# Attention layer with convolutional projections and a block-quantised linear feed-forward stage

A Trainium2 kernel in raw Bass, and a series of changes to it. Each change is traced through the code, then its result is given.

The kernel runs in four stages, and inside each one the engines work in parallel and are ordered by counted semaphores. The first folds convolution and projection weights into `m_t` and builds `side_bias`; the second projects queries, keys, values and two gates in chunks of 512 positions. The third runs 32 attention iterations, each for four heads and 512 queries: over 16 key tiles the tensor engine computes scores (`st`), the scalar engine exponentiates them into slots of `e` (`exps`), and the tensor engine multiplies by the values (`pv`), while segment items find the row maxima of later query blocks. The fourth normalises each of eight chunks, quantises the result, applies a linear layer and normalises again. PSUM banks and SBUF slots are handed on through counts such as `e_ready`, `pv_done`, `t_evac` and `out_ready`.

## The inputs

The reference program's inputs, by name, type and shape:

~~~text
L0_attn_x: float32 [2, 2048, 256]
L0_attn_Wq_w: float32 [256, 256]
L0_attn_Wq_b: float32 [256]
L0_attn_Wk_w: float32 [256, 256]
L0_attn_Wk_b: float32 [256]
L0_attn_Wv_w: float32 [256, 256]
L0_attn_Wv_b: float32 [256]
L0_attn_convq_w: float32 [256, 256, 3]
L0_attn_convq_b: float32 [256]
L0_attn_convk_w: float32 [256, 256, 3]
L0_attn_convk_b: float32 [256]
L0_attn_qproj_w: float32 [256, 512]
L0_attn_qproj_b: float32 [256]
L0_attn_kproj_w: float32 [256, 512]
L0_attn_kproj_b: float32 [256]
L0_attn_tau1_w: float32 [512, 1, 3]
L0_attn_tau1_b: float32 [512]
L0_attn_tau2_w: float32 [16, 512, 1]
L0_attn_tau2_b: float32 [16]
L0_attn_del1_w: float32 [512, 1, 3]
L0_attn_del1_b: float32 [512]
L0_attn_del2_w: float32 [16, 512, 1]
L0_attn_del2_b: float32 [16]
L0_attn_out_w: float32 [256, 256]
L0_attn_out_b: float32 [256]
L0_ffn_weight: float32 [256, 256]
L0_ffn_bias: float32 [256]
L0_ffn_delta_w: float32 [256, 8]
L0_ffn_delta_act: float32 [1]
~~~

## The kernel

This version passes the check below. Parts that the changes do not touch are left out, as marked.

~~~python
from contextlib import ExitStack
import concourse.bass as bass
from concourse import mybir
F32 = mybir.dt.float32
BF16 = mybir.dt.bfloat16
I32 = mybir.dt.int32
ALU = mybir.AluOpType
ACT = mybir.ActivationFunctionType
AX = mybir.AxisListType
P = 128
NB, L, D = 2, 2048, 256
H, DK = 16, 16
CT = D // P
TAPS = 3
LP = L + TAPS - 1
CH = 512
NQ = L // CH
NCHUNK = NB * NQ
TT = CH // P
HG = 4
NG = NB * H // HG
NIT = NG * NQ
KT = L // P
TERMS = 6
ROW_AUG = TERMS * DK
ROW_MAX = ROW_AUG + 3
K_S = ROW_MAX
K_ST = ROW_MAX + 3
Q_PARTS = (0, 0, 0, 1, 1, 2)
K_PARTS = (0, 1, 2, 0, 1, 0)
VW = DK + 1
BLOCK = 32
NBLK = D // BLOCK
EPS = 1e-5
TINY = 1e-30
LN2 = 0.6931471805599453
EXPONENT = 0x7F800000
GROUP_DMAS = 2 * TERMS + 1
def chain(eng, sem, base=0):
    count = [0]
    def link(instruction):
        count[0] += 1
        instruction.then_inc(sem, 1)
        eng.wait_ge(sem, base + count[0])
    link.count = count
    return link
def quantise(nc, link, v, x, n, work, scratch, small, factor):
    p2, sc, rs = small
    blocks = lambda t: t.rearrange("p n (k e) -> p (n k) e", e=BLOCK)
    wide = lambda t: t.unsqueeze(2).broadcast_to([P, n * NBLK, BLOCK])
    link(nc.vector.tensor_reduce(p2, blocks(x), AX.X, ALU.max, apply_absolute_value=True))
    link(nc.vector.tensor_scalar(p2, p2, TINY, None, ALU.max))
    link(nc.vector.tensor_scalar(p2.bitcast(I32), p2.bitcast(I32), EXPONENT, None, ALU.bitwise_and))
    if factor.shape[-1] == 1:
        link(nc.vector.tensor_scalar(sc, p2, 0.25, factor, ALU.mult, ALU.mult))
    else:
        link(nc.vector.scalar_tensor_tensor(sc, p2, 0.25, factor, ALU.mult, ALU.mult))
    link(nc.vector.reciprocal(rs, sc))
    link(nc.vector.tensor_tensor(blocks(work), blocks(x), wide(rs), ALU.mult))
    link(nc.vector.tensor_scalar(work, work, 6.0, -6.0, ALU.min, ALU.max))
    link(nc.vector.tensor_scalar(scratch.bitcast(I32), work.bitcast(I32), EXPONENT, None, ALU.bitwise_and))
    link(nc.vector.tensor_scalar(scratch, scratch, 1.0, 0.75 * 2.0**23, ALU.max, ALU.mult))
    link(nc.vector.tensor_tensor(work, work, scratch, ALU.add))
    link(nc.vector.tensor_tensor(work, work, scratch, ALU.subtract))
    return nc.vector.tensor_tensor(blocks(v), blocks(work), wide(sc), ALU.mult)
def layer_kernel(nc, t, out):
    dram = lambda name, shape, dt: nc.dram_tensor(name, shape, dt, kind="Internal").ap()
# ... lines 68 to 73 left out
    with ExitStack() as top:
        def sb(ctx, name, shape, dt=F32):
            return ctx.enter_context(nc.sbuf_tensor(name, shape, dt))
        def sem(name):
            return top.enter_context(nc.semaphore(name))
        ps = top.enter_context(nc.psum_tensor("ps", [P, 8, CH], F32))
# ... lines 80 to 117 left out
        N_X, N_DW = CT + 2, 8
        with ExitStack() as s1:
# ... lines 120 to 130 left out
            N_W = 3
            with nc.Block() as block:
                @block.sync
                def _(sp):
                    for s, side in enumerate("qk"):
                        sp.dma_start(conv[:, s], t[f"conv{side}"].rearrange("(a p) t c -> p a t c", p=P)).then_inc(w_loaded[s], 16)
                        sp.dma_start(proj[:, s], t[f"proj{side}"].rearrange("(a p) o -> p a o", p=P)).then_inc(w_loaded[s], 16)
                        sp.dma_start(w_in[:, s], t[f"w{side}"].rearrange("(a p) i -> p a i", p=P)).then_inc(w_loaded[s], 16)
                    sp.dma_start(biases[:], t["biases"]).then_inc(w_loaded[1], 16)
                    for c in range(CT):
                        sp.dma_start(x_t[:, c, 0], t["x_t"][c, :, 0]).then_inc(x_loaded, 16)
                    sp.dma_start(wv_t[:], t["wv"].rearrange("(a p) o -> p a o", p=P)).then_inc(x_loaded, 16)
                    sp.dma_start(bv_bc[:], t["bv"].partition_broadcast(P)).then_inc(x_loaded, 16)
                    for c in range(CT):
                        sp.dma_start(x_t[:, c, 1], t["x_t"][c, :, 1]).then_inc(x1_loaded, 16)
                    sp.dma_start(fw[:], t["ffn_w"].rearrange("(a p) i -> p a i", p=P)).then_inc(ffn_loaded, 16)
                    sp.dma_start(wo_t[:], t["wo"].rearrange("(a p) o -> p a o", p=P)).then_inc(ffn_loaded, 16)
                    for dst, name in ((bo_bc, "bo"), (bf_bc, "bf")):
                        sp.dma_start(dst[:], t[name].partition_broadcast(P)).then_inc(ffn_loaded, 16)
                @block.scalar
                def _(act):
                    act.dma_start(fd[:], t["ffn_dw"].rearrange("(a p) k -> p a k", p=P)).then_inc(fd_loaded, 16)
                    act.dma_start(da[:], t["ffn_da"].partition_broadcast(P)).then_inc(fd_loaded, 16)
                    for k, name in enumerate(("tau", "del")):
                        act.dma_start(dw_w[:, k], t[f"{name}1w"].rearrange("(a p) r t -> p a r t", p=P)).then_inc(dw_loaded, 16)
                        act.dma_start(dw_b[:, k], t[f"{name}1b"].rearrange("(a p) r -> p a r", p=P)).then_inc(dw_loaded, 16)
                        act.dma_start(pw_w[:, k], t[f"{name}2w"].rearrange("p (j h) -> p j h", h=H)).then_inc(dw_loaded, 16)
                        act.dma_start(pw_b[32 * k:32 * k + H, :], t[f"{name}2b"].unsqueeze(1)).then_inc(dw_loaded, 16)
                    act.wait_ge(fd_loaded, 32)
                    nc.scalar.activation(fd[:], fd[:], ACT.Tanh, scale=4.0).then_inc(fd_tanh, 1)
                    nc.scalar.activation(da[:], da[:], ACT.Tanh, scale=4.0).then_inc(fd_tanh, 1)
                    act.wait_ge(fd_tanh, 2)
                    nc.scalar.activation(fd[:], fd[:], ACT.Exp, scale=0.5 * LN2).then_inc(fd_exp, 1)
                    nc.scalar.activation(act_factor[:], da[:], ACT.Exp, scale=0.5 * LN2).then_inc(fd_exp, 1)
                @block.gpsimd
                def _(pool):
                    nc.gpsimd.memset(ident_f[:], 0.0).then_inc(ident_ready, 1)
                    nc.gpsimd.memset(ident_b[:], 0.0).then_inc(ident_ready, 1)
                    nc.gpsimd.memset(eps_col[:], EPS).then_inc(ident_ready, 1)
                    pool.wait_ge(ident_ready, 3)
                    for n, ones in enumerate((k_set[ROW_AUG:P, :], q_set[ROW_AUG:P, :], v_all[:, :, :, DK:VW])):
                        nc.gpsimd.memset(ones, 1.0).then_inc(ones_set, 1)
                        pool.wait_ge(ones_set, n + 1)
                    for m in (ident_f, ident_b):
                        nc.gpsimd.affine_select(out=m[:], in_=m[:], compare_op=ALU.not_equal, fill=1.0, base=0,
                                                pattern=[[-1, P]], channel_multiplier=1).then_inc(ident_ready, 1)
                @block.tensor
                def _(pe):
                    half = lambda n: ps[:, n // 2, (n % 2) * D:(n % 2 + 1) * D]
                    for s in range(2):
                        pe.wait_ge(w_loaded[s], 16 * N_W + 16 * s)
                        for t_ in range(TAPS):
                            for c in range(CT):
                                for m in range(CT):
                                    last = nc.tensor.matmul(half(6 * s + CT * t_ + c), conv[:, s, m, t_, P * c:P * (c + 1)],
                                                            proj[:, s, CT + m, :], start=(m == 0), stop=(m == CT - 1))
                            last.then_inc(d_full, 1)
                    for s in range(2):
                        pe.wait_ge(d_out, 6 * (s + 1))
                        for t_ in range(TAPS):
                            for i in range(CT):
                                for c in range(CT):
                                    last = nc.tensor.matmul(half(6 * s + CT * t_ + i), w_in[:, s, c, P * i:P * (i + 1)],
                                                            d_t[:, s, c, t_, :], start=(c == 0), stop=(c == CT - 1))
                            last.then_inc(m_full, 1)
                    for s in range(2):
                        for o in range(CT):
                            cols = slice(P * o, P * (o + 1))
                            column = lambda k: ps[:, 6, (s * CT + o) * 3 + k:(s * CT + o) * 3 + k + 1]
                            pairs = [(d_t[:, s, c, t_, cols], b_in[:, s, c:c + 1]) for t_ in range(TAPS) for c in range(CT)]
                            pairs += [(proj[:, s, CT + m, cols], b_conv[:, s, m:m + 1]) for m in range(CT)]
                            for k, group in enumerate((pairs, pairs[:CT], pairs[2 * CT:3 * CT])):
                                for n, (w, v) in enumerate(group):
                                    last = nc.tensor.matmul(column(k), w, v, start=(n == 0), stop=(n == len(group) - 1))
                    last.then_inc(beta_full, 1)
                @block.vector
                def _(dve):
                    link = chain(dve, dve_chain)
                    dve.wait_ge(w_loaded[0], 16 * N_W)
                    dve.wait_ge(w_loaded[1], 16 * N_W + 16)
                    for s in range(2):
                        for t_ in range(TAPS):
                            dve.wait_ge(d_full, TAPS * s + t_ + 1)
                            for c in range(CT):
                                src = ps[:, 3 * s + t_, D * c:D * (c + 1)]
                                if t_ == 1:
                                    nc.vector.tensor_tensor(d_t[:, s, c, t_, :], src, proj[:, s, c, :], ALU.add).then_inc(d_out, 1)
                                else:
                                    nc.vector.tensor_copy(d_t[:, s, c, t_, :], src).then_inc(d_out, 1)
                    for s in range(2):
                        for t_ in range(TAPS):
                            dve.wait_ge(m_full, TAPS * s + t_ + 1)
                            nc.vector.tensor_copy(m_t[:, s, :, t_, :], ps[:, 3 * s + t_, :].rearrange("p (c o) -> p c o", c=CT)).then_inc(m_out, 1)
                    dve.wait_ge(beta_full, 1)
                    for s in range(2):
                        for o in range(CT):
                            cols = ps[:, 6, (s * CT + o) * 3:(s * CT + o) * 3 + 3]
                            bias = side_bias[:, s, o]
                            link(nc.vector.tensor_tensor(bias[:, 0:1], cols[:, 0:1], b_proj[:, s, o:o + 1], ALU.add))
                            for k in (1, 2):
                                link(nc.vector.tensor_scalar(bias[:, k:k + 1], cols[:, k:k + 1], -1.0, bias[:, 0:1], ALU.mult, ALU.add))
                    link(nc.vector.tensor_scalar(side_bias[:, 1], side_bias[:, 1], DK ** -0.5, None, ALU.mult))
        group_loaded = sem("group_loaded")
        with ExitStack() as s2:
            x_v = sb(s2, "x_v", [P, CT, CH])
            hid = sb(s2, "hid", [P, 2, CT, 2, CH])
            kx = sb(s2, "kx", [P, CT, CH])
            qx = sb(s2, "qx", [P, CT, CH])
            rem = sb(s2, "rem", [P, CH])
            k_sp = sb(s2, "k_sp", [P, CT, 3, CH], BF16)
            q_sp = sb(s2, "q_sp", [P, CT, 3, CH], BF16)
            td = sb(s2, "td", [48, CH])
            d_sp = sb(s2, "d_sp", [48, 3, CH], BF16)
# ... lines 244 to 265 left out
            COMBOS = [(k, c, r) for c in range(CT) for r in range(2) for k in range(2)]
            DVE2 = 8 + (2 * CT + 1) * 3
            with nc.Block() as block:
                @block.sync
                def _(sp):
                    for s_ in (*k_stored, *q_stored, d_stored, tau_stored):
                        sp.sem_inc(s_, 16)
                    def chunk(n):
# ... lines 274 to 293 left out
                        for o in range(CT):
                            sp.wait_ge(q_split, CT * n + o + 1)
                            store_parts(q_parts, q_sp, o, q_stored[o])
                    def wait_stores(chunks):
                        for s_ in (*k_stored, *q_stored, d_stored):
                            sp.wait_ge(s_, 16 * (chunks + 1))
                    with sp.Fori(0, NQ, 1) as n:
                        chunk(n)
# ... lines 302 to 304 left out
                    with sp.Fori(NQ, NCHUNK, 1) as n:
                        chunk(n)
                    wait_stores(NCHUNK)
                    sp.wait_ge(group_loaded, 16 * GROUP_DMAS * 2)
                @block.scalar
                def _(act):
                    act.sem_inc(td_ready, 1)
                    act.sem_inc(k_evac, CT)
                    act.wait_ge(dw_loaded, 16 * N_DW)
                    act.wait_ge(x_loaded, 16 * N_X)
                    act.wait_ge(x1_loaded, 16 * CT)
                    with act.Fori(0, NB, 1) as b:
                        for q in range(NQ):
                            n = b * NQ + q
                            act.wait_ge(td_full, n + 1)
                            for k, c, r in COMBOS:
                                nc.scalar.activation(hid[:, k, c, r], x_t[:, c, bass.ds(b, 1), q * CH + 1:q * CH + 1 + CH].rearrange("p b l -> p (b l)"),
                                                     ACT.Identity, bias=dw_b[:, k, c, r:r + 1], scale=dw_w[:, k, c, r, 1:2]).then_inc(mid_ready, 1)
                            for o in range(CT):
                                act.wait_ge(k_full, CT * n + o + 1)
                                act.wait_ge(k_split, CT * n + o + 1)
                                for which, cols in edges(q):
                                    last = nc.scalar.activation(kx[:, o, cols], ps[:, o, cols], ACT.Identity,
                                                                bias=side_bias[:, 1, o, which:which + 1], scale=DK ** -0.5)
                                last.then_inc(k_evac, 1)
                            for j, (k, c, r) in enumerate(COMBOS):
                                act.wait_ge(conv_done, 8 * n + j + 1)
                                y = hid[:, k, c, r]
                                nc.scalar.activation(y, y, ACT.Gelu).then_inc(gelu_done, 1)
                            act.wait_ge(td_full, n + 2)
                            act.wait_ge(tau_stored, 16 * n + 16)
                            act.wait_ge(d_split, n + 1)
                            nc.scalar.activation(td[0:H, :], ps[0:H, 6, :], ACT.Sigmoid, bias=pw_b[0:H, :])
                            nc.scalar.activation(td[32:32 + H, :], ps[32:32 + H, 6, :], ACT.Sigmoid, bias=pw_b[32:32 + H, :]).then_inc(td_ready, 1)
                @block.gpsimd
                def _(pool):
                    pool.wait_ge(x_loaded, 16 * N_X)
                    pool.wait_ge(x1_loaded, 16 * CT)
                    with pool.Fori(0, NCHUNK, 1) as n:
                        pool.wait_ge(v_full, 2 * n + 2)
                        nc.gpsimd.tensor_copy(x_v[:], x_t[:, :, bass.ds(n // NQ, 1), bass.ds((n % NQ) * CH + 1, CH)]
                                              .rearrange("p c b l -> p c (b l)")).then_inc(x_ready, 1)
                @block.vector
                def _(dve):
# ... lines 349 to 361 left out
                    with dve.Fori(0, NB, 1) as b:
                        for q in range(NQ):
                            n = b * NQ + q
                            link = chain(dve, dve2, n * DVE2)
                            for tap in (0, 2):
                                for j, (k, c, r) in enumerate(COMBOS):
# ... lines 368 to 372 left out
                                    ins = nc.vector.scalar_tensor_tensor(
                                        y, x_t[:, c, bass.ds(b, 1), q * CH + tap:q * CH + tap + CH].rearrange("p b l -> p (b l)"),
                                        dw_w[:, k, c, r, tap:tap + 1], y, ALU.mult, ALU.add)
                                    ins.then_inc(dve2 if tap == 0 else conv_done, 1)
                            link.count[0] = 8
                            for o in range(CT):
# ... lines 379 to 381 left out
                            for v in range(2):
                                dve.wait_ge(v_full, 2 * n + v + 3)
                                nc.vector.tensor_tensor(
                                    v_all[:, bass.ds(n * TT + 2 * v, 2), :, 0:DK], ps[:, 4 + v, :].rearrange("p (a h d) -> p a h d", a=2, h=H),
                                    bv_bc[:].rearrange("p (h d) -> p h d", h=H).unsqueeze(1).broadcast_to([P, 2, H, DK]), ALU.add).then_inc(v_evac, 1)
                            dve.wait_ge(td_ready, n + 2)
                            dve.wait_ge(d_stored, 16 * n + 16)
# ... lines 389 to 402 left out
                def _(pe):
# ... lines 404 to 408 left out
                    with pe.Fori(0, NB, 1) as b:
                        for q in range(NQ):
                            n = b * NQ + q
                            x = lambda c, lo: x_t[:, c, bass.ds(b, 1), lo:lo + CH].rearrange("p b l -> p (b l)")
                            def project(side, bank, o, done):
                                for m in range(TAPS * CT):
                                    c, tap = m // TAPS, m % TAPS
                                    last = nc.tensor.matmul(ps[:, bank, :], m_t[:, side, c, tap, P * o:P * (o + 1)], x(c, q * CH + tap),
                                                            start=(m == 0), stop=(m == TAPS * CT - 1))
                                last.then_inc(done, 1)
# ... lines 419 to 428 left out
                                last.then_inc(v_full, 1)
                            pe.wait_ge(td_ready, n + 1)
                            for j, (k, c, r) in enumerate(COMBOS):
                                pe.wait_ge(gelu_done, 8 * n + j + 1)
                                last = nc.tensor.matmul(ps[32 * k:32 * k + H, 6, :], pw_w[:, k, 2 * c + r, :], hid[:, k, c, r, :],
                                                        start=(j < 2), stop=(j >= 6))
                            last.then_inc(td_full, 1)
                            for o in range(CT):
                                pe.wait_ge(q_evac, CT * n + o + 1)
                                project(0, 2 + o, o, q_full)
        early.close()
        with ExitStack() as s3:
            E_BUFS = 4
            v_grp = sb(s3, "v_grp", [P, KT, HG, 32])
            e = sb(s3, "e", [P, E_BUFS, HG * CH])
            ev = sb(s3, "ev", [P, CH])
            mx = sb(s3, "mx", [P, HG * TT, NQ])
            nm = sb(s3, "nm", [P, HG * TT])
            nm_rem = sb(s3, "nm_rem", [P, 2, HG * TT])
            nm_pad = sb(s3, "nm_pad", [P, P], BF16)
            nm_parts = nm_pad[:, 0:3 * HG * TT].rearrange("p (h t q) -> p h t q", h=HG, t=3)
            nm_rows = sb(s3, "nm_rows", [3 * HG * TT, P], BF16)
            st_full = sem("st_full")
            e_ready = sem("e_ready")
            pv_done = sem("pv_done")
# ... lines 454 to 462 left out
            NM_LINKS = 4
            ROWS_INC = 16 * HG
            UNITS = HG * TT * NQ
            LEAD = 24
            DEFER = 6
            ROWS_AT = 13
            bank = lambda slot: 5 + slot % 3
            class Segment:
                def __init__(self, items, base, first=False):
                    self.items, self.base, self.first = items, base, first
                def wait_bank(self, pe, s):
# ... lines 474 to 488 left out
            def offsets(j):
                keys = (j // NQ) % 2 * (HG * L)
                return keys, keys + (j % NQ) * CH
            def pe_item(pe, seg, s, i, where):
                j, u = seg.items[s]
                if u == "rows":
                    pe.wait_ge(nm_ready, i + j + 1)
                    seg.wait_bank(pe, s)
                    nc.tensor.transpose(ps[:, bank(s), 0:P // 2].bitcast(BF16), nm_pad[:], ident_b[:]).then_inc(s_full, 1)
                else:
                    h, qt, kc = u // (TT * NQ), u // NQ % TT, u % NQ
                    keys, queries = where[j]
                    seg.wait_bank(pe, s)
                    nc.tensor.matmul(ps[:, bank(s), :], q_set[0:K_S, bass.ds(queries + (h * L + qt * P), P)],
                                     k_set[0:K_S, bass.ds(keys + (h * L + kc * CH), CH)], start=True, stop=True).then_inc(s_full, 1)
            def dve_items(dve, seg, i):
                parts = lambda t_: nm_parts[:, :, t_]
                cols = lambda x: x.rearrange("p (h q) -> p h q", h=HG)
                todo = []
                def negated(n):
                    if n == 0:
                        link(nc.vector.tensor_reduce(nm[:], mx[:], AX.X, ALU.max, negate=True))
                    else:
                        dve.wait_ge(dve3, chain_base + n)
                        src, part = (nm[:] if n < 3 else nm_rem[:, 0]), (n - 1) // 2
                        if n % 2:
                            nc.vector.tensor_copy(parts(part), cols(src)).then_inc(dve3, 1)
                        elif n == 2:
                            nc.vector.tensor_tensor(cols(nm_rem[:, 0]), cols(src), parts(0), ALU.subtract).then_inc(dve3, 1)
                        else:
                            nc.vector.tensor_tensor(parts(2), cols(src), parts(1), ALU.subtract).then_inc(nm_ready, 1)
                last_unit = max(n for n, (j, u) in enumerate(seg.items) if u == UNITS - 1)
                for s, (j, u) in enumerate(seg.items):
                    if u == "rows":
                        for n in todo:
                            negated(n)
                        todo = []
                        seg.wait_item(dve, s)
                        dve.wait_ge(rows_set, (i + j + 1) * ROWS_INC)
                        nc.vector.tensor_copy(nm_rows[:], ps[0:3 * HG * TT, bank(s), 0:P // 2].bitcast(BF16)).then_inc(s_free, 1)
                        continue
                    seg.wait_item(dve, s)
                    nc.vector.reduce_max(mx[:, u // NQ, u % NQ:u % NQ + 1], ps[:, bank(s), :], AX.X).then_inc(s_free, 1)
                    if s == last_unit:
                        dve.wait_ge(s_free, seg.base + (s + 1))
                        chain_base = (i + j) * NM_LINKS
                        link = chain(dve, dve3, chain_base)
                        negated(0)
                        todo = [1, 2, 3, 4]
                    elif todo:
                        negated(todo.pop(0))
            def act_rows(act, j, seg):
                act.wait_ge(s_free, seg.base + (next(s for s, item in enumerate(seg.items) if item[1] == "rows") + 1))
                _, queries = offsets(j)
                for h in range(HG):
                    act.dma_start(q_set[ROW_MAX:ROW_MAX + 3, bass.ds(queries + h * L, CH)].rearrange("t (a l) -> t a l", a=TT),
                                  nm_rows[h * 3 * TT:(h + 1) * 3 * TT, :]).then_inc(rows_set, 16)
            with nc.Block() as block:
                @block.tensor
                def _(pe):
                    pe.sem_inc(pv_done, E_BUFS)
                    for s in range(len(lead_in.items)):
                        pe_item(pe, lead_in, s, 0, {0: (0, 0), 1: (0, CH)})
                    def st(i, kt, pair, where):
                        keys, queries = where
                        pe.wait_ge(e_ready, 2 * KT * i + (2 * kt + pair + 1))
                        for h in (2 * pair, 2 * pair + 1):
                            last = nc.tensor.matmul(ps[:, h, :], k_set[0:K_ST, bass.ds(keys + (h * L + kt * P), P)],
                                                    q_set[0:K_ST, bass.ds(queries + h * L, CH)], start=True, stop=True)
                        last.then_inc(st_full, 1)
                    def pv(i, kt):
                        if kt == 0:
                            pe.wait_ge(att_evac, i + 1)
                        if kt % 4 == 0:
                            pe.wait_ge(v_ready, 4 * i + (kt // 4 + 1))
                        pe.wait_ge(e_ready, 2 * KT * i + (2 * kt + 4))
                        for h in range(HG):
                            last = nc.tensor.matmul(ps[32 * h:32 * (h + 1), 4, :], v_grp[:, kt, h, :], e[:, kt % E_BUFS, h * CH:(h + 1) * CH],
                                                    start=(kt == 0), stop=(kt == KT - 1))
                        last.then_inc(pv_done, 1)
                    def iteration(i, items, more):
                        seg = segment(i, items) if items else None
                        fixed = isinstance(i, int)
                        where = {j: offsets(i + j) if fixed else tuple(pe.snap(r) for r in offsets(i + j))
                                 for j in ((0, 1, 2) if more and len(items) == len(steady) else (0, 1) if more else (0,))}
                        if len(items) == len(steady):
                            pe.wait_ge(group_loaded, (i + 2) // NQ * (16 * GROUP_DMAS) + 16 * GROUP_DMAS)
                        spots = KT * 2 if len(items) == len(steady) else KT * 3 // 2
                        issued = 0
                        for d in range(KT // 2):
                            for n, (kt, pair) in enumerate((2 * d + 2 + n // 2, n % 2) for n in range(4)):
                                if kt < KT:
                                    st(i, kt, pair, where[0])
                                elif more:
                                    if kt == KT and pair == 0:
                                        pe.wait_ge(rows_set, ROWS_INC * (i + 3))
                                    st(i + 1, kt - KT, pair, where[1])
                                upto = min(len(items) * (4 * d + n + 1) // spots, len(items))
                                for s in range(issued, upto):
                                    pe_item(pe, seg, s, i, where)
                                issued = upto
                            pv(i, 2 * d)
                            pv(i, 2 * d + 1)
                    pe.wait_ge(rows_set, ROWS_INC * 2)
                    for kt in range(2):
                        for pair in range(2):
                            st(0, kt, pair, offsets(0))
                    with pe.Fori(0, NIT - 2, 1) as i:
                        iteration(i, steady, True)
                    iteration(NIT - 2, ending, True)
                    iteration(NIT - 1, [], False)
                @block.scalar
                def _(act):
                    act.sem_inc(e_ready, 2)
                    act.sem_inc(att_evac, 1)
                    act.sem_inc(rows_set, ROWS_INC)
                    act_rows(act, 0, lead_in)
                    def exps(i, kt):
                        for pair in range(2):
                            act.wait_ge(st_full, 2 * KT * i + (2 * kt + pair + 1))
                            if pair == 0:
                                act.wait_ge(pv_done, KT * i + (kt + 1))
                            nc.scalar.activation(e[:, kt % E_BUFS, 2 * pair * CH:2 * (pair + 1) * CH],
                                                 ps[:, 2 * pair:2 * pair + 2, :].rearrange("p a q -> p (a q)"), ACT.Exp).then_inc(e_ready, 1)
                    def iteration(i, items):
                        seg = segment(i, items)
                        for kt in range(2, KT):
                            exps(i, kt)
                            if kt == ROWS_AT and items:
                                act_rows(act, i + 1, seg)
                        if items:
                            for kt in range(2):
                                exps(i + 1, kt)
                        act.wait_ge(pv_done, KT * i + (KT + E_BUFS))
                        act.wait_ge(att_stored, 16 * i + 16)
                        nc.scalar.activation(ev[:], ps[:, 4, :], ACT.Copy).then_inc(att_evac, 1)
                    for kt in range(2):
                        exps(0, kt)
                    with act.Fori(0, NIT - 2, 1) as i:
                        iteration(i, steady)
                    iteration(NIT - 2, ending)
                    iteration(NIT - 1, [])
                    act.wait_ge(rows_set, ROWS_INC * (NIT + 1))
                @block.vector
                def _(dve):
                    nc.vector.memset(nm_pad[:], 0.0)
                    dve_items(dve, lead_in, 0)
                    with dve.Fori(0, NIT - 2, 1) as i:
                        dve_items(dve, segment(i, steady), i)
                    dve_items(dve, segment(NIT - 2, ending), NIT - 2)
                @block.gpsimd
                def _(pool):
                    def refill(i, c):
                        g = i // NQ
                        nc.gpsimd.tensor_copy(
                            v_grp[:, 4 * c:4 * (c + 1), :, 0:VW],
                            v_all[:, bass.ds(g // 4 * KT + 4 * c, 4), bass.ds(g % 4 * HG, HG), :]).then_inc(v_ready, 1)
                    nc.gpsimd.memset(v_grp[:], 0.0).then_inc(v_zero, 1)
                    pool.wait_ge(v_zero, 1)
                    for c in range(4):
                        refill(0, c)
                    with pool.Fori(0, NIT - 1, 1) as i:
                        for c in range(4):
                            pool.wait_ge(pv_done, KT * i + (4 * c + 4 + E_BUFS))
                            refill(i + 1, c)
                @block.sync
                def _(sp):
                    sp.sem_inc(att_stored, 16)
                    def store(i):
                        sp.wait_ge(att_evac, i + 2)
                        sp.dma_start(att[bass.ds(i, 1)].rearrange("i p q -> (i p) q"), ev[:]).then_inc(att_stored, 16)
                    def four(g):
                        for q in range(NQ):
                            store(g * NQ + q)
                    four(0)
                    with sp.Fori(1, NG - 1, 1) as g:
                        sp.wait_ge(st_full, g * (2 * KT * NQ))
                        group_load(sp, (g + 1) // 4, (g + 1) % 4 * HG, (g + 1) % 2 * (HG * L), group_loaded)
                        four(g)
                    four(NG - 1)
                    sp.wait_ge(att_stored, 16 * (NIT + 1))
                    sp.wait_ge(group_loaded, 16 * GROUP_DMAS * NG)
        with ExitStack() as s4:
# ... lines 672 to 709 left out
            A_INC, QUANT_LINKS = 16 * 2 * HG, 11
            tok = lambda bank0, a: ps[:, bank0 + a // 2, (a % 2) * D:(a % 2 + 1) * D]
            def at_least(n, k):
                return not isinstance(n, int) or n >= k
            def chunks(eng, step, tail=None):
                for n in range(2):
                    step(n, 0, n)
                with eng.Fori(1, NCHUNK // 2, 1) as m:
                    for p in range(2):
                        step(m * 2 + p, m, p)
                if tail:
                    tail()
            with nc.Block() as block:
                @block.sync
                def _(sp):
# ... lines 725 to 758 left out
                    for p in range(2):
                        store(NCHUNK - 2 + p, p)
                        sp.wait_ge(out_stored[p], 16 * (NCHUNK // 2) + 16)
                @block.gpsimd
                def _(pool):
                    def step(n, m, p):
                        wide = lambda x: x[:].unsqueeze(1).broadcast_to([P, TT, D])
                        pool.wait_ge(x_in_loaded[p], m * 16 + 16)
                        nc.gpsimd.tensor_tensor(x_in[:, p], x_in[:, p], wide(bo_bc), ALU.add).then_inc(x_biased, 1)
                        pool.wait_ge(a_loaded[p], m * A_INC + A_INC)
                        nc.gpsimd.tensor_tensor(a_t[:, p], a_t[:, p], r_t[:, p], ALU.mult).then_inc(a_norm, 1)
                        if at_least(n, 1):
                            bias_y(n - 1)
                    def bias_y(n):
                        pool.wait_ge(y_ready, n + 1)
                        if at_least(n, 1):
                            pool.wait_ge(f_full, n * 2)
                        nc.gpsimd.tensor_tensor(yb[:], y1[:], bf_bc[:].unsqueeze(1).broadcast_to([P, TT, D]), ALU.add).then_inc(y_biased, 1)
                    pool.wait_ge(ffn_loaded, 16 * 4)
                    chunks(pool, step, lambda: bias_y(NCHUNK - 1))
                @block.tensor
                def _(pe):
# ... lines 781 to 796 left out
                    def linear(n):
                        pe.wait_ge(xq_ready, n + 1)
                        for a in range(TT):
                            if at_least(n, 1) and a % 2 == 0:
                                pe.wait_ge(t_evac, n * 2 + (a // 2 - 1))
                            for c in range(CT):
                                last = nc.tensor.transpose(ps[:, 2 + a // 2, ((a % 2) * CT + c) * P:((a % 2) * CT + c + 1) * P], xq[:, a, P * c:P * (c + 1)], ident_f[:])
                            if a % 2:
                                last.then_inc(t_full, 1)
                        pe.wait_ge(y_biased, n + 1)
                        if at_least(n, 1):
                            pe.wait_ge(out_ready, n)
                        for a in range(TT):
                            if a % 2 == 0:
                                pe.wait_ge(t_evac, n * 2 + (a // 2 + 1))
                            nc.tensor.matmul(tok(4, a), ident_f[:], yb[:, a, :], start=True, stop=False)
                            for c in range(CT):
                                last = nc.tensor.matmul(tok(4, a), xq_t[:, a, c, :], fw_q[:, c, :], start=False, stop=(c == CT - 1))
                            if a % 2:
                                last.then_inc(f_full, 1)
                    def step(n, m, p):
                        project(n, p)
                        if isinstance(n, int) and n == 0:
                            pe.wait_ge(fw_ready, 1)
                        else:
                            linear(n - 1)
                    chunks(pe, step, lambda: linear(NCHUNK - 1))
                @block.scalar
                def _(act):
                    def norm(k, n, bank0, y, done):
                        act.wait_ge(mean[k], n + 1)
                        nc.scalar.activation(std[k][:], mv[k][:, :, 1], ACT.Sqrt, bias=eps_col[:]).then_inc(root[k], 1)
                        act.wait_ge(affine[k], n + 1)
                        for a in range(TT):
                            last = nc.scalar.activation(y[:, a], tok(bank0, a), ACT.Identity, scale=rstd[k][:, a:a + 1], bias=shift[k][:, a:a + 1])
                        last.then_inc(done, 1)
                    def second(n, m, p):
                        act.wait_ge(out_stored[p], m * 16 + 16)
                        norm(1, n, 4, o_sb[:, p], out_ready)
                    def step(n, m, p):
                        if at_least(n, 1):
                            act.wait_ge(xq_ready, n)
                            act.wait_ge(y_biased, n)
                        norm(0, n, 0, y1, y_ready)
                        if at_least(n, 1):
                            second(n - 1, m + p - 1, 1 - p)
                            act.wait_ge(f_full, n * 2)
                        for k in range(2):
                            act.wait_ge(t_full, n * 2 + (k + 1))
                            nc.scalar.activation(xq_t[:, 2 * k:2 * k + 2].rearrange("p a c q -> p (a c q)"), ps[:, 2 + k, :], ACT.Copy).then_inc(t_evac, 1)
                    chunks(act, step, lambda: second(NCHUNK - 1, NCHUNK // 2 - 1, 1))
                @block.vector
                def _(dve):
                    dve.wait_ge(z_loaded, 16 * HG)
                    nc.vector.reciprocal(rz[:], z[:]).then_inc(z_ready, 1)
                    link = chain(dve, chain_w)
                    dve.wait_ge(ffn_loaded, 16 * 4)
                    quantise(nc, link, xq[:, 0:CT], fw[:], CT, work[:, 0:CT], scr[:, 0:CT], [s[:, 0:CT * NBLK] for s in small],
                             fd[:].rearrange("p a k -> p (a k)")).then_inc(fq_ready, 1)
                    dve.wait_ge(ft_full, 1)
                    nc.vector.tensor_copy(fw_q[:], ps[:, 7, :].rearrange("p (i o) -> p i o", i=CT)).then_inc(fw_ready, 1)
                    dve.wait_ge(fw_ready, 1)
                    def moments(k, n, full, bank0):
                        for a in range(TT):
                            if a % 2 == 0:
                                dve.wait_ge(full, n * 2 + (a // 2 + 1))
                            last = nc.vector.bn_stats(stats[k][:, a], tok(bank0, a))
                        last.then_inc(chain_norm[k], 1)
                        dve.wait_ge(chain_norm[k], n * 2 + 1)
                        dve.sem_inc(dve_step, 1)
                        for a in range(TT):
                            last = nc.vector.bn_aggr(mv[k][:, a], stats[k][:, a])
                        last.then_inc(mean[k], 1)
                    def scale_shift(k, n):
                        dve.wait_ge(root[k], n + 1)
                        nc.vector.reciprocal(rstd[k][:], std[k][:]).then_inc(chain_norm[k], 1)
                        dve.wait_ge(chain_norm[k], n * 2 + 2)
                        nc.vector.scalar_tensor_tensor(shift[k][:], mv[k][:, :, 0], -1.0, rstd[k][:], ALU.mult, ALU.mult).then_inc(affine[k], 1)
                    def step(n, m, p):
                        moments(0, n, o_full, 0)
                        if at_least(n, 1):
                            scale_shift(0, n)
                            moments(1, n - 1, f_full, 4)
                            scale_shift(1, n - 1)
                        else:
                            scale_shift(0, n)
                        dve.wait_ge(y_ready, n + 1)
                        if at_least(n, 1):
                            dve.wait_ge(t_full, n * 2)
                        link = chain(dve, chain_quant, n * QUANT_LINKS)
                        quantise(nc, link, xq[:], y1[:], TT, work[:], scr[:], [s[:] for s in small], act_factor[:]).then_inc(xq_ready, 1)
                        assert link.count[0] == QUANT_LINKS
                    def tail():
                        moments(1, NCHUNK - 1, f_full, 4)
                        scale_shift(1, NCHUNK - 1)
                    chunks(dve, step, tail)
def kernel(**inputs):
    import numpy as np
    import concourse.bacc as bacc
    from concourse.bass_utils import run_bass_kernel_spmd
    a = {k.removeprefix("L0_"): np.asarray(v) for k, v in inputs.items()}
    x = a["attn_x"]
    x_t = np.zeros((CT, P, NB, LP), x.dtype)
    x_t[:, :, :, 1:L + 1] = x.transpose(2, 0, 1).reshape(CT, P, NB, L)
    arrays = {"x": x.reshape(NB * L, D), "x_t": x_t}
# ... lines 902 to 916 left out
    t = {k[3:]: nc.dram_tensor(k, v.shape, mybir.dt.from_np(v.dtype), kind="ExternalInput").ap() for k, v in arrays.items()}
    out = nc.dram_tensor("out", (NB * L, D), F32, kind="ExternalOutput").ap()
# ... lines 919 to 922 left out
~~~

## The check

Each version is built for the chip and then run in the instruction-level simulator with its race detector on. The run must end, and the outputs must be finite and agree with the reference within bounds. A version can fail by a data race (a PSUM bank conflict among them), a semaphore race, a deadlock, NaN or inf, wrong values, a read of memory that it has not written, or a refusal by the build. The simulator fills memory that was never written with NaN and refuses most reads of bytes that still belong to an earlier tile.

## Change 1, to the kernel above

~~~diff
--- before.py
+++ after.py
@@ -874,18 +874,16 @@
                         nc.vector.scalar_tensor_tensor(shift[k][:], mv[k][:, :, 0], -1.0, rstd[k][:], ALU.mult, ALU.mult).then_inc(affine[k], 1)
                     def step(n, m, p):
                         moments(0, n, o_full, 0)
-                        if at_least(n, 1):
-                            scale_shift(0, n)
-                            moments(1, n - 1, f_full, 4)
-                            scale_shift(1, n - 1)
-                        else:
-                            scale_shift(0, n)
+                        scale_shift(0, n)
                         dve.wait_ge(y_ready, n + 1)
                         if at_least(n, 1):
                             dve.wait_ge(t_full, n * 2)
                         link = chain(dve, chain_quant, n * QUANT_LINKS)
                         quantise(nc, link, xq[:], y1[:], TT, work[:], scr[:], [s[:] for s in small], act_factor[:]).then_inc(xq_ready, 1)
                         assert link.count[0] == QUANT_LINKS
+                        if at_least(n, 1):
+                            moments(1, n - 1, f_full, 4)
+                            scale_shift(1, n - 1)
                     def tail():
                         moments(1, NCHUNK - 1, f_full, 4)
                         scale_shift(1, NCHUNK - 1)
~~~

The change moves the vector engine's `moments(1, n - 1, ...)` and `scale_shift(1, n - 1)` from before chunk `n`'s `quantise` to after it. Two things are to be checked: whether the waits on `y_ready`, `t_full`, `mean[1]` and `f_full` form no cycle in the new order, and whether PSUM banks 4 and 5 keep chunk `n - 1` until `moments` has read them.

In step n the vector engine waits for `y_ready` n + 1 and `t_full` 2n, runs `quantise`, and only then waits for `f_full` up to 2n in `moments(1, n - 1, f_full, 4)`. The scalar engine runs `norm(0, n, 0, y1, y_ready)` before `second`, so `y_ready` needs no `mean[1]` of chunk n - 1. The transposes of `linear(n - 1)` give `t_full` 2n after `xq_ready` n and `t_evac` 2n - 2. Its matmuls give `f_full` 2n after `y_biased` n, `out_ready` n - 1 and `t_evac` 2n. None of these stands behind `second(n - 1, ...)`, the one that awaits `mean[1]` n, so there is no cycle.

`linear(n)` writes banks 4 and 5, `tok(4, a)`, after `pe.wait_ge(out_ready, n)`. That count needs `affine[1]` n from `scale_shift(1, n - 1)`, which follows `moments(1, n - 1, ...)` in the vector queue; there `bn_aggr` waits on `chain_norm[1]` from the last `bn_stats`. The Trainium skill's PSUM page calls this queue strict FIFO, so all four reads precede the overwrite. `quantise` between them writes `xq`, `work`, `scr` and `small`, and neither bank.

Verdict: it passes the check.

Result: the version passed the check.

## Change 2, to the kernel above

~~~diff
--- before.py
+++ after.py
@@ -438,6 +438,7 @@
                                 project(0, 2 + o, o, q_full)
         early.close()
         with ExitStack() as s3:
+            AHEAD = 1
             E_BUFS = 4
             v_grp = sb(s3, "v_grp", [P, KT, HG, 32])
             e = sb(s3, "e", [P, E_BUFS, HG * CH])
@@ -573,24 +574,28 @@
                                  for j in ((0, 1, 2) if more and len(items) == len(steady) else (0, 1) if more else (0,))}
                         if len(items) == len(steady):
                             pe.wait_ge(group_loaded, (i + 2) // NQ * (16 * GROUP_DMAS) + 16 * GROUP_DMAS)
-                        spots = KT * 2 if len(items) == len(steady) else KT * 3 // 2
+                        spots = KT * 3 if len(items) == len(steady) else KT * 9 // 4
                         issued = 0
-                        for d in range(KT // 2):
-                            for n, (kt, pair) in enumerate((2 * d + 2 + n // 2, n % 2) for n in range(4)):
+                        def some_items(spot):
+                            nonlocal issued
+                            upto = min(len(items) * (spot + 1) // spots, len(items))
+                            for s in range(issued, upto):
+                                pe_item(pe, seg, s, i, where)
+                            issued = upto
+                        for k in range(KT):
+                            kt = k + AHEAD
+                            for pair in range(2):
                                 if kt < KT:
                                     st(i, kt, pair, where[0])
                                 elif more:
                                     if kt == KT and pair == 0:
                                         pe.wait_ge(rows_set, ROWS_INC * (i + 3))
                                     st(i + 1, kt - KT, pair, where[1])
-                                upto = min(len(items) * (4 * d + n + 1) // spots, len(items))
-                                for s in range(issued, upto):
-                                    pe_item(pe, seg, s, i, where)
-                                issued = upto
-                            pv(i, 2 * d)
-                            pv(i, 2 * d + 1)
+                                some_items(3 * k + pair)
+                            pv(i, k)
+                            some_items(3 * k + 2)
                     pe.wait_ge(rows_set, ROWS_INC * 2)
-                    for kt in range(2):
+                    for kt in range(AHEAD):
                         for pair in range(2):
                             st(0, kt, pair, offsets(0))
                     with pe.Fori(0, NIT - 2, 1) as i:
@@ -612,17 +617,17 @@
                                                  ps[:, 2 * pair:2 * pair + 2, :].rearrange("p a q -> p (a q)"), ACT.Exp).then_inc(e_ready, 1)
                     def iteration(i, items):
                         seg = segment(i, items)
-                        for kt in range(2, KT):
+                        for kt in range(AHEAD, KT):
                             exps(i, kt)
                             if kt == ROWS_AT and items:
                                 act_rows(act, i + 1, seg)
                         if items:
-                            for kt in range(2):
+                            for kt in range(AHEAD):
                                 exps(i + 1, kt)
                         act.wait_ge(pv_done, KT * i + (KT + E_BUFS))
                         act.wait_ge(att_stored, 16 * i + 16)
                         nc.scalar.activation(ev[:], ps[:, 4, :], ACT.Copy).then_inc(att_evac, 1)
-                    for kt in range(2):
+                    for kt in range(AHEAD):
                         exps(0, kt)
                     with act.Fori(0, NIT - 2, 1) as i:
                         iteration(i, steady)
~~~

The change shortens the lead of the `st` matmuls and `exps` over `pv` from two key tiles to `AHEAD = 1`, and spreads the segment items over three spots per tile. Two things are to be checked: whether the "rows" item is issued before the tensor engine needs an `exps` held behind `act_rows`, and whether the `e_ready` and `pv_done` counts match the new order across iterations.

The version it starts from has 32 spots per steady iteration. A "rows" item after spot 25 would stand behind `st(i, 15, 0)`, which needs `exps(i, 14)`, held behind `act_rows` at `ROWS_AT = 13`. That version passes, so 26/32 of the list contains the item. Now 39/48 is the same share: the item goes out by spot 38 = 3 * 12 + 2, after `pv(i, 12)`, with `exps` needed only through tile 12. In `ending` all items go out by spot 35, after `pv(i, 11)`. The first place holds.

`e_ready` starts at 2 and `pv_done` at 4. `st(i, kt, pair)` waits for 32i + 2kt + pair + 1, the `exps` of tile kt - 1 that read its banks; `pv(i, k)` waits for 32i + 2k + 4, both halves of `exps(i, k)`. `exps(i, kt)` waits for the `pv` four tiles back, the last reader of slot `kt % E_BUFS`, and 16 divides by 4, so slots line up across iterations. The scalar engine takes tiles 1 to 15, then tile 0 of the next, each once. `exps(i + 1, 0)` needs `st(i + 1, 0, pair)`, issued before `pv(i, 15)`, so the copy to `ev` is reached before `pv(i + 1, 0)` needs `att_evac`.

Verdict: it passes the check.

Result: the version passed the check.

## Change 3, on top of change 2

~~~diff
--- before.py
+++ after.py
@@ -197,9 +197,10 @@
                         for o in range(CT):
                             cols = slice(P * o, P * (o + 1))
                             column = lambda k: ps[:, 6, (s * CT + o) * 3 + k:(s * CT + o) * 3 + k + 1]
-                            pairs = [(d_t[:, s, c, t_, cols], b_in[:, s, c:c + 1]) for t_ in range(TAPS) for c in range(CT)]
-                            pairs += [(proj[:, s, CT + m, cols], b_conv[:, s, m:m + 1]) for m in range(CT)]
-                            for k, group in enumerate((pairs, pairs[:CT], pairs[2 * CT:3 * CT])):
+                            for k in range(TAPS):
+                                group = [(d_t[:, s, c, k, cols], b_in[:, s, c:c + 1]) for c in range(CT)]
+                                if k == 1:
+                                    group += [(proj[:, s, CT + m, cols], b_conv[:, s, m:m + 1]) for m in range(CT)]
                                 for n, (w, v) in enumerate(group):
                                     last = nc.tensor.matmul(column(k), w, v, start=(n == 0), stop=(n == len(group) - 1))
                     last.then_inc(beta_full, 1)
@@ -838,6 +839,12 @@
                     def second(n, m, p):
                         act.wait_ge(out_stored[p], m * 16 + 16)
                         norm(1, n, 4, o_sb[:, p], out_ready)
+                    def transposed(n):
+                        if at_least(n, 1):
+                            act.wait_ge(f_full, n * 2)
+                        for k in range(2):
+                            act.wait_ge(t_full, n * 2 + (k + 1))
+                            nc.scalar.activation(xq_t[:, 2 * k:2 * k + 2].rearrange("p a c q -> p (a c q)"), ps[:, 2 + k, :], ACT.Copy).then_inc(t_evac, 1)
                     def step(n, m, p):
                         if at_least(n, 1):
                             act.wait_ge(xq_ready, n)
@@ -879,18 +886,16 @@
                         nc.vector.scalar_tensor_tensor(shift[k][:], mv[k][:, :, 0], -1.0, rstd[k][:], ALU.mult, ALU.mult).then_inc(affine[k], 1)
                     def step(n, m, p):
                         moments(0, n, o_full, 0)
-                        if at_least(n, 1):
-                            scale_shift(0, n)
-                            moments(1, n - 1, f_full, 4)
-                            scale_shift(1, n - 1)
-                        else:
-                            scale_shift(0, n)
+                        scale_shift(0, n)
                         dve.wait_ge(y_ready, n + 1)
                         if at_least(n, 1):
                             dve.wait_ge(t_full, n * 2)
                         link = chain(dve, chain_quant, n * QUANT_LINKS)
                         quantise(nc, link, xq[:], y1[:], TT, work[:], scr[:], [s[:] for s in small], act_factor[:]).then_inc(xq_ready, 1)
                         assert link.count[0] == QUANT_LINKS
+                        if at_least(n, 1):
+                            moments(1, n - 1, f_full, 4)
+                            scale_shift(1, n - 1)
                     def tail():
                         moments(1, NCHUNK - 1, f_full, 4)
                         scale_shift(1, NCHUNK - 1)
~~~

The change makes the bias matmuls write one tap per PSUM column, adds an uncalled function `transposed`, and moves `moments(1, n - 1, ...)` and `scale_shift(1, n - 1)` after `quantise`. Two things are to be checked: whether the vector code building `side_bias` reads the columns with the meaning they now have, and whether the waits between `quantise`, `second` and `linear` form no cycle.

In the version it starts from, column 0 holds all three taps and the `b_conv` products, column 1 holds tap 0 and column 2 holds tap 2. Now `column(k)` holds tap k alone, and the `b_conv` products go to column 1. The vector lines are unchanged: `bias[:, 0:1]` is `cols[:, 0:1]` plus `b_proj`, which is now tap 0 plus `b_proj`, without taps 1 and 2 and without the convolution bias. From that, `bias[:, 1:2]` subtracts column 1, now tap 1 with the convolution bias, and `bias[:, 2:3]` subtracts column 2. All three entries are wrong for s = 0 and s = 1, the "q" and "k" sides. The scalar engine adds `side_bias[:, 1, o, which:which + 1]` to the keys.

`second(n - 1, ...)` awaits `mean[1]`, now set after `quantise` of chunk n. That `quantise` needs `y_ready` n + 1, given before `second`, and `t_full` 2n, given by transposes of `linear(n - 1)` that wait for `xq_ready` n and `t_evac` 2n - 2. No cycle forms, and `transposed` is never called. Every count is met, so the run ends with biases that lack terms: the values are wrong.

Verdict: it gives wrong values.

Result: the version gave wrong values.

~~~text
output 0 (2, 2048, 256): relative error 3.801e-01 (under 2e-2 is asked for); farthest at (0, 570, 5): 2.190532922744751 for -0.9689257740974426
~~~

## Change 4, on top of change 2

~~~diff
--- before.py
+++ after.py
@@ -197,9 +197,10 @@
                         for o in range(CT):
                             cols = slice(P * o, P * (o + 1))
                             column = lambda k: ps[:, 6, (s * CT + o) * 3 + k:(s * CT + o) * 3 + k + 1]
-                            pairs = [(d_t[:, s, c, t_, cols], b_in[:, s, c:c + 1]) for t_ in range(TAPS) for c in range(CT)]
-                            pairs += [(proj[:, s, CT + m, cols], b_conv[:, s, m:m + 1]) for m in range(CT)]
-                            for k, group in enumerate((pairs, pairs[:CT], pairs[2 * CT:3 * CT])):
+                            for k in range(TAPS):
+                                group = [(d_t[:, s, c, k, cols], b_in[:, s, c:c + 1]) for c in range(CT)]
+                                if k == 1:
+                                    group += [(proj[:, s, CT + m, cols], b_conv[:, s, m:m + 1]) for m in range(CT)]
                                 for n, (w, v) in enumerate(group):
                                     last = nc.tensor.matmul(column(k), w, v, start=(n == 0), stop=(n == len(group) - 1))
                     last.then_inc(beta_full, 1)
@@ -226,9 +227,10 @@
                         for o in range(CT):
                             cols = ps[:, 6, (s * CT + o) * 3:(s * CT + o) * 3 + 3]
                             bias = side_bias[:, s, o]
-                            link(nc.vector.tensor_tensor(bias[:, 0:1], cols[:, 0:1], b_proj[:, s, o:o + 1], ALU.add))
+                            link(nc.vector.tensor_reduce(bias[:, 0:1], cols, AX.X, ALU.add))
+                            link(nc.vector.tensor_tensor(bias[:, 0:1], bias[:, 0:1], b_proj[:, s, o:o + 1], ALU.add))
                             for k in (1, 2):
-                                link(nc.vector.tensor_scalar(bias[:, k:k + 1], cols[:, k:k + 1], -1.0, bias[:, 0:1], ALU.mult, ALU.add))
+                                link(nc.vector.tensor_scalar(bias[:, k:k + 1], cols[:, 2 * k - 2:2 * k - 1], -1.0, bias[:, 0:1], ALU.mult, ALU.add))
                     link(nc.vector.tensor_scalar(side_bias[:, 1], side_bias[:, 1], DK ** -0.5, None, ALU.mult))
         group_loaded = sem("group_loaded")
         with ExitStack() as s2:
@@ -838,18 +840,21 @@
                     def second(n, m, p):
                         act.wait_ge(out_stored[p], m * 16 + 16)
                         norm(1, n, 4, o_sb[:, p], out_ready)
+                    def transposed(n):
+                        if at_least(n, 1):
+                            act.wait_ge(f_full, n * 2)
+                        for k in range(2):
+                            act.wait_ge(t_full, n * 2 + (k + 1))
+                            nc.scalar.activation(xq_t[:, 2 * k:2 * k + 2].rearrange("p a c q -> p (a c q)"), ps[:, 2 + k, :], ACT.Copy).then_inc(t_evac, 1)
                     def step(n, m, p):
                         if at_least(n, 1):
                             act.wait_ge(xq_ready, n)
                             act.wait_ge(y_biased, n)
                         norm(0, n, 0, y1, y_ready)
                         if at_least(n, 1):
+                            transposed(n - 1)
                             second(n - 1, m + p - 1, 1 - p)
-                            act.wait_ge(f_full, n * 2)
-                        for k in range(2):
-                            act.wait_ge(t_full, n * 2 + (k + 1))
-                            nc.scalar.activation(xq_t[:, 2 * k:2 * k + 2].rearrange("p a c q -> p (a c q)"), ps[:, 2 + k, :], ACT.Copy).then_inc(t_evac, 1)
-                    chunks(act, step, lambda: second(NCHUNK - 1, NCHUNK // 2 - 1, 1))
+                    chunks(act, step, lambda: (transposed(NCHUNK - 1), second(NCHUNK - 1, NCHUNK // 2 - 1, 1)))
                 @block.vector
                 def _(dve):
                     dve.wait_ge(z_loaded, 16 * HG)
~~~

The change stores one tap's bias per PSUM column and sums the columns on the vector engine, and moves the `xq_t` copies into `transposed(n - 1)`, called one step later. Two things are to be checked: whether `side_bias` receives the same full and edge biases, and whether `linear(n - 1)` gets its `t_evac` counts without waiting on work that itself awaits `linear(n - 1)`.

Column 0 now holds tap 0, column 1 tap 1 with the `b_conv` products, and column 2 tap 2. `tensor_reduce` over `cols` adds all three, and `b_proj` is added next, which is the same full bias. For k = 1 the slice `2 * k - 2:2 * k - 1` is column 0, so tap 0 is subtracted; for k = 2 it is column 2, so tap 2 is. These are the old edge biases. The Trainium skill's PSUM page states that a group's first matmul clears written bits and not data, so finished columns stay; `link` counts its own extra step.

In step n the scalar engine runs `norm(0, n, 0, y1, y_ready)`, then `transposed(n - 1)`, then `second(n - 1, ...)`. `transposed(n - 1)` waits for `f_full` 2n - 2 and `t_full` 2n. The transposes of `linear(n - 1)` need `xq_ready` n and `t_evac` 2n - 2, given in step n - 1. Its matmuls need `out_ready` n - 1, also from step n - 1, and `t_evac` 2n, given before `second(n - 1, ...)`. The vector engine finishes `scale_shift(0, n)` before it awaits the `f_full` 2n that these matmuls give. The last call, `transposed(NCHUNK - 1)`, completes two increments for each of eight chunks.

Verdict: it passes the check.

Result: the version passed the check.

## Change 5, on top of change 2

~~~diff
--- before.py
+++ after.py
@@ -439,7 +439,7 @@
         early.close()
         with ExitStack() as s3:
             AHEAD = 1
-            E_BUFS = 4
+            E_BUFS = 3
             v_grp = sb(s3, "v_grp", [P, KT, HG, 32])
             e = sb(s3, "e", [P, E_BUFS, HG * CH])
             ev = sb(s3, "ev", [P, CH])
~~~

The change lowers `E_BUFS`, the number of slots in `e`, from 4 to 3. Two things are to be checked: whether the `pv_done` wait in `exps` covers the last reader of slot `kt % E_BUFS` when one iteration follows another, and whether the other `pv_done` waits, in `refill`'s loop and before the copy to `ev`, still count the same `pv` calls.

`pv_done` starts at `E_BUFS`, now 3, and `exps(i, kt)` waits for 16i + kt + 1, so 16i + kt - 2 calls of `pv` are complete: all through three tiles back. Within an iteration that covers the last reader of slot `kt % 3`. But 16 is not a multiple of 3: tile 15 lies in slot 0, and tile 0 of the next iteration lies in slot 0 as well. `exps(i + 1, 0)` waits for 16i + 17, which needs 14 calls of iteration i, through `pv(i, 13)`. The reader of slot 0 is `pv(i, 15)`.

At k = 15 the tensor engine issues `st(i + 1, 0, 0)` and `st(i + 1, 0, 1)` before `pv(i, 15)`. `st_full` therefore lets the scalar engine write `e[:, 0, 0:1024]` while `pv(i, 15)` has yet to read it. That `pv` waits for `e_ready` 32i + 34, the second half of `exps(i, 15)`, which does not include the new write. Neither order is enforced.

The other waits hold: `4 * c + 4 + E_BUFS` still means `pv(i, 4c + 3)`, and `KT + E_BUFS` still means `pv(i, 15)`. The race on slot 0 of `e` stands at the first change of iteration.

Verdict: it fails with a data race.

Result: the version failed with a data race.

~~~text
RaceCondition: Single-core race (core 0)
READ(e) without proper synchronization with prior op WRITE(e) which is Activation instruction #223, but this READ is only synchronized with Activation instructions through #222.
Prior Instruction I-4269 : ACT Activation wait:S[pv_done]>=R[Activation_tmp_4266] out=[dt.float32@e_set:[[6144, 128], [1, 1024]]] in=[dt.float32@ps_set:[[4096, 128], [1, 1024]], 0, 1, 0] func=ActivationFunctionType.Exp  update:S[e_ready]++1
Current Instruction I-3570 :  PE Matmult wait:S[e_ready]>=R[PE_tmp_3567] out=[dt.float32@ps_set+2048:[[4096, 32], [1, 512]]] in=[dt.float32@e_set:[[6144, 128], [1, 512]], dt.float32@v_grp_set+1920:[[2048, 128], [1, 32]]] start_tensor_calc=False stop_tensor_calc=True tile_size=(128, 32) tile_position=(0, 0) 
~~~

## Change 6, on top of change 4

~~~diff
--- before.py
+++ after.py
@@ -852,9 +852,12 @@
                             act.wait_ge(y_biased, n)
                         norm(0, n, 0, y1, y_ready)
                         if at_least(n, 1):
-                            transposed(n - 1)
                             second(n - 1, m + p - 1, 1 - p)
-                    chunks(act, step, lambda: (transposed(NCHUNK - 1), second(NCHUNK - 1, NCHUNK // 2 - 1, 1)))
+                            act.wait_ge(f_full, n * 2)
+                        for k in range(2):
+                            act.wait_ge(t_full, n * 2 + (k + 1))
+                            nc.scalar.activation(xq_t[:, 2 * k:2 * k + 2].rearrange("p a c q -> p (a c q)"), ps[:, 2 + k, :], ACT.Copy).then_inc(t_evac, 1)
+                    chunks(act, step, lambda: second(NCHUNK - 1, NCHUNK // 2 - 1, 1))
                 @block.vector
                 def _(dve):
                     dve.wait_ge(z_loaded, 16 * HG)
@@ -884,18 +887,16 @@
                         nc.vector.scalar_tensor_tensor(shift[k][:], mv[k][:, :, 0], -1.0, rstd[k][:], ALU.mult, ALU.mult).then_inc(affine[k], 1)
                     def step(n, m, p):
                         moments(0, n, o_full, 0)
-                        if at_least(n, 1):
-                            scale_shift(0, n)
-                            moments(1, n - 1, f_full, 4)
-                            scale_shift(1, n - 1)
-                        else:
-                            scale_shift(0, n)
+                        scale_shift(0, n)
                         dve.wait_ge(y_ready, n + 1)
                         if at_least(n, 1):
                             dve.wait_ge(t_full, n * 2)
                         link = chain(dve, chain_quant, n * QUANT_LINKS)
                         quantise(nc, link, xq[:], y1[:], TT, work[:], scr[:], [s[:] for s in small], act_factor[:]).then_inc(xq_ready, 1)
                         assert link.count[0] == QUANT_LINKS
+                        if at_least(n, 1):
+                            moments(1, n - 1, f_full, 4)
+                            scale_shift(1, n - 1)
                     def tail():
                         moments(1, NCHUNK - 1, f_full, 4)
                         scale_shift(1, NCHUNK - 1)
~~~

The change puts the `xq_t` copies back into the scalar engine's `step` after `second`, leaving `transposed` uncalled, and moves `moments(1, n - 1, ...)` and `scale_shift(1, n - 1)` after `quantise`. Two things are to be checked: whether `second(n - 1)` gets `mean[1]` without a cycle through `xq_ready` or `t_full`, and whether `linear` leaves banks 4 and 5 intact until `moments` has read them.

`second(n - 1, ...)` awaits `mean[1]` n, which the vector engine now gives after `quantise` of chunk n. That `quantise` awaits two counts. `y_ready` n + 1 comes from `norm(0, n, 0, y1, y_ready)`, which the scalar engine runs before `second`. `t_full` 2n comes from the transposes of `linear(n - 1)`, after `xq_ready` n and `t_evac` 2n - 2. `moments` then awaits `f_full` 2n, for which `linear(n - 1)` needs `out_ready` n - 1 and `t_evac` 2n, both from scalar step n - 1. The scalar engine's waits for `t_full` 2n + 1 and 2n + 2 stand after `second` and need `xq_ready` n + 1, given before `mean[1]` n. No wait leads back. The copies in `step` cover chunks 0 to 7, two `t_evac` each.

The matmuls of `linear(n)` into `tok(4, a)` stand behind `pe.wait_ge(out_ready, n)`. The n-th `out_ready` comes from the last activation of `norm(1, n - 1, ...)`, after `affine[1]` n. `scale_shift(1, n - 1)` gives that after `moments(1, n - 1, ...)`, whose `bn_aggr` waits for the last `bn_stats`. Both readers of banks 4 and 5 are done before `linear(n)` writes them.

Verdict: it passes the check.

Result: the version passed the check.

## Change 7, on top of change 4

~~~diff
--- before.py
+++ after.py
@@ -884,18 +884,16 @@
                         nc.vector.scalar_tensor_tensor(shift[k][:], mv[k][:, :, 0], -1.0, rstd[k][:], ALU.mult, ALU.mult).then_inc(affine[k], 1)
                     def step(n, m, p):
                         moments(0, n, o_full, 0)
-                        if at_least(n, 1):
-                            scale_shift(0, n)
-                            moments(1, n - 1, f_full, 4)
-                            scale_shift(1, n - 1)
-                        else:
-                            scale_shift(0, n)
+                        scale_shift(0, n)
                         dve.wait_ge(y_ready, n + 1)
                         if at_least(n, 1):
                             dve.wait_ge(t_full, n * 2)
                         link = chain(dve, chain_quant, n * QUANT_LINKS)
                         quantise(nc, link, xq[:], y1[:], TT, work[:], scr[:], [s[:] for s in small], act_factor[:]).then_inc(xq_ready, 1)
                         assert link.count[0] == QUANT_LINKS
+                        if at_least(n, 1):
+                            moments(1, n - 1, f_full, 4)
+                            scale_shift(1, n - 1)
                     def tail():
                         moments(1, NCHUNK - 1, f_full, 4)
                         scale_shift(1, NCHUNK - 1)
~~~

The change moves the vector engine's `moments(1, n - 1, ...)` and `scale_shift(1, n - 1)` after chunk `n`'s `quantise`, with the scalar engine still running `transposed(n - 1)` before `second(n - 1)`. Two things are to be checked: whether the waits on `t_full`, `t_evac`, `f_full` and `mean[1]` form no cycle, and whether `quantise` overwrites `xq` only after `linear(n - 1)` has transposed it.

The scalar engine's step n is `norm(0, n, 0, y1, y_ready)`, `transposed(n - 1)`, `second(n - 1, ...)`. The vector engine's is `moments(0, n, ...)`, `scale_shift(0, n)`, `quantise`, then chunk n - 1's moments. `quantise` needs `y_ready` n + 1, from the first scalar part, and `t_full` 2n, from the transposes of `linear(n - 1)`, which need `xq_ready` n and `t_evac` 2n - 2 of the previous step. `transposed(n - 1)` needs the same `t_full` and `f_full` 2n - 2, and brings `t_evac` to 2n. With that and `out_ready` n - 1, `linear(n - 1)` gives `f_full` 2n, `moments(1, n - 1, ...)` gives `mean[1]` n, and `second` proceeds. Each wait is fed by a part that stands earlier, so there is no cycle.

`quantise` writes `xq` only in its last operation, behind `dve.wait_ge(t_full, n * 2)`. `linear` adds 1 to `t_full` on the last transpose of a = 1 and of a = 3, so 2n means both halves of chunk n - 1. The Trainium skill's TensorE page states that matmuls complete in program order, and a transpose is one, so all eight reads of `xq` precede the overwrite.

Verdict: it passes the check.

Result: the version passed the check.
